# A change to a kernel

A Trainium2 kernel in raw Bass. Each change is traced through the code before it is run; then its result is given, and at the end why.

## The inputs

The reference program's inputs, by name, type and shape:

~~~text
dense_ctx: float32 [2048, 16]
ids: int32 [2048, 39]
tbl_0: float32 [1000, 32]
tbl_1: float32 [125000, 32]
tbl_2: float32 [12500, 32]
tbl_3: float32 [1250, 32]
tbl_4: float32 [1000, 32]
tbl_5: float32 [1250, 32]
tbl_6: float32 [125000, 32]
tbl_7: float32 [125000, 32]
tbl_8: float32 [1250, 32]
tbl_9: float32 [1250, 32]
tbl_10: float32 [1000, 32]
tbl_11: float32 [125000, 32]
tbl_12: float32 [1250, 32]
tbl_13: float32 [1000, 32]
tbl_14: float32 [125000, 32]
tbl_15: float32 [125000, 32]
tbl_16: float32 [1000, 32]
tbl_17: float32 [125000, 32]
tbl_18: float32 [1250, 32]
tbl_19: float32 [12500, 32]
tbl_20: float32 [1250, 32]
tbl_21: float32 [1250, 32]
tbl_22: float32 [1250, 32]
tbl_23: float32 [12500, 32]
tbl_24: float32 [12500, 32]
tbl_25: float32 [1250, 32]
tbl_26: float32 [1000, 32]
tbl_27: float32 [1250, 32]
tbl_28: float32 [1000, 32]
tbl_29: float32 [1000, 32]
tbl_30: float32 [12500, 32]
tbl_31: float32 [1250, 32]
tbl_32: float32 [12500, 32]
tbl_33: float32 [1250, 32]
tbl_34: float32 [1000, 32]
tbl_35: float32 [1000, 32]
tbl_36: float32 [1000, 32]
tbl_37: float32 [1250, 32]
tbl_38: float32 [1250, 32]
W_top1: float32 [208, 512]
b_top1: float32 [512]
W_top2: float32 [512, 256]
b_top2: float32 [256]
W_top3: float32 [256, 1]
L0_rec_W1: float32 [1521, 128]
L0_rec_W2: float32 [2496, 128]
~~~

## The kernel

This version passes the check below. Lines that stand in the diff are not repeated here, as marked.

~~~python
from contextlib import ExitStack
import concourse.bass as bass
from concourse import mybir
F32 = mybir.dt.float32
BF16 = mybir.dt.bfloat16
I32 = mybir.dt.int32
ALU = mybir.AluOpType
ACT = mybir.ActivationFunctionType
P = 128
F = 39
D = 32
Q = 4
HID = 64
FIN1 = 64
CONV2 = 128
B = 2048
TILES = B // P
PAIRS = TILES // 2
PLACES = 32
HALF = PLACES // 2
COLS = HALF * Q * D
THIRDS = 3
ROWS = THIRDS * F
PRODUCTS = [(0, 1), (1, 2), (1, 3), (0, 2), (2, 3), (0, 3)]
LAST_USE = {1: 3, 2: 5, 3: 6}
STEPS = len(PRODUCTS) + 1
LAST_AT = 64
LAST_SHIFT = LAST_AT % F
W1T = -(-F * F // P)
W1LAST = F * F - (W1T - 1) * P
FH = -(-F // 2)
GS = HID + F
GM = Q * F
GROUPS = [3, 3, 3, 3, 3, 1]
SPREAD = sum(GROUPS[:3])
ZRING = 3
AHEAD = 2
CRING = 4
DENSE = 16
T1 = 512
T2 = 256
ROTATION = [(0, 0, 0), (1, 4, 6), (3, 15, 14), (10, 20, 27)]
# ... lines 43 to 49 stand in the diff
        def sem(name):
            return ctx.enter_context(nc.semaphore(name))
        ids_tile = [sb(f"ids_tile{u}", [P, F], I32) for u in range(2)]
        emb = [sb(f"emb{u}", [P, F * D], F32) for u in range(2)]
# ... lines 54 to 60 stand in the diff
        arena = sb("arena", [P, 2 * FH * 2 * P], F32)
        gram2 = arena[:, 0:FH * 2 * P].rearrange("p (h b) -> p h b", h=FH)
        gram1 = arena[:, FH * 2 * P:2 * FH * 2 * P].rearrange("p (h b) -> p h b", h=FH)
        w_fin2 = sb("w_fin2", [P, FH, CONV2], F32)
# ... lines 65 to 71 stand in the diff
        wt3 = sb("wt3", [P, T2 // P], F32)
        bias1 = sb("bias1", [P, T1 // P], F32)
        bias2 = sb("bias2", [P, T2 // P], F32)
        y_col = sb("y_col", [P, TILES], F32)
        y_row = sb("y_row", [TILES, P], F32)
        n_fold = W1T * STEPS * P // 2
        n_w1p = W1T * 3 * HID // 2
        fold = arena[:, 0:n_fold].bitcast(BF16).rearrange("p (t c) -> p t c", t=W1T)
        w1_parts = arena[:, n_fold:n_fold + n_w1p].bitcast(BF16).rearrange("p (s t k) -> p s t k", s=3, t=W1T)
        o = n_fold + n_w1p
        w1_in = arena[:, o:o + W1T * HID].rearrange("p (t k) -> p t k", t=W1T)
        w1_rem = arena[:, o + W1T * HID:o + 2 * W1T * HID].rearrange("p (t k) -> p t k", t=W1T)
        act1 = [arena[:, u * 2048:(u + 1) * 2048].rearrange("p (m b) -> p m b", m=T1 // P) for u in range(2)]
        act2 = [arena[:, 4096 + u * 1024:4096 + (u + 1) * 1024].rearrange("p (m b) -> p m b", m=T2 // P)
                for u in range(2)]
# ... lines 87 to 95 stand in the diff
        moves_begun = sem("moves_begun")
        gathered = [sem(f"gathered{u}") for u in range(2)]
        consts_loaded = sem("consts_loaded")
        fold_loaded = sem("fold_loaded")
        w1_loaded = sem("w1_loaded")
        fin_loaded = sem("fin_loaded")
        mlp_loaded = sem("mlp_loaded")
        zeroed = sem("zeroed")
        w1_split = sem("w1_split")
        w_folded = sem("w_folded")
        w_ready = sem("w_ready")
        arena_zero = sem("arena_zero")
# ... lines 108 to 116 stand in the diff
        last_squared = sem("last_squared")
        hid_first = sem("hid_first")
        hid_steps = sem("hid_steps")
        hid_turned = sem("hid_turned")
        xdiag_ready = sem("xdiag_ready")
        gram_filled = sem("gram_filled")
        gram_out = sem("gram_out")
        fin_done = sem("fin_done")
        fin_half_out = sem("fin_half_out")
        fin_out = sem("fin_out")
        l1_done = sem("l1_done")
        l1_act = sem("l1_act")
        l1_act_v = sem("l1_act_v")
        l2_done = sem("l2_done")
        l2_act = sem("l2_act")
        y_done = sem("y_done")
        y_copied = sem("y_copied")
# ... lines 134 to 139 stand in the diff
            sp.dma_start(ids_tile[1][:, :], ids_t[1]).then_inc(ids_loaded[1], 16)
            sp.wait_ge(zeroed, 1)
            w1_hid = W1[0:(W1T - 1) * P, 0:HID].rearrange("(t p) k -> p t k", p=P)
            sp.dma_start(w1_in[:, 0:W1T - 1, :], w1_hid).then_inc(w1_loaded, 16)
            sp.dma_start(w1_in[0:W1LAST, W1T - 1, :], W1[(W1T - 1) * P:F * F, 0:HID]).then_inc(w1_loaded, 16)
            sp.dma_start(fold, fold_c).then_inc(fold_loaded, 16)
            sp.dma_start(identf[:, :], identf_c).then_inc(consts_loaded, 16)
            sp.dma_start(dense_in[:, :, :], dense.rearrange("(t p) c -> p t c", p=P)).then_inc(consts_loaded, 16)
            sp.wait_ge(zeroed, 3)
            sp.dma_start(w_fin2[:, 0:FH - 1, :],
                         W2[0:(FH - 1) * P, :].rearrange("(h p) n -> p h n", p=P)).then_inc(fin_loaded, 16)
            sp.dma_start(w_fin2[0:HID, FH - 1, :], W2[(FH - 1) * P:F * HID, :]).then_inc(fin_loaded, 16)
            w1_fin = W1[:, HID:HID + FIN1].rearrange("(i r) k -> r i k", r=F)
            for h in range(FH):
                sp.dma_start(w_fin1[0:F, h, :], w1_fin[:, 2 * h, :]).then_inc(fin_loaded, 16)
                if h < FH - 1:
                    sp.dma_start(w_fin1[64:64 + F, h, :], w1_fin[:, 2 * h + 1, :]).then_inc(fin_loaded, 16)
            with nc.allow_non_contiguous_dma(reason="a few hundred words"):
# ... lines 158 to 165 stand in the diff
                    back = STEPS * (chunk - 2) + LAST_USE[3] if u == 1 else STEPS * (chunk - 1) + LAST_USE[u - 1]
                    if not (isinstance(back, int) and back <= 0):
                        sp.wait_ge(multiplied, back)
                        sp.sem_inc(moves_begun, 1)
                    for g in range(THIRDS):
                        r = ROTATION[u][g]
                        sp.dma_start(x_moved[slot][g * F:(g + 1) * F, :],
                                     x_rows[k % 2][r:r + F, :]).then_inc(moved[slot], 16)
            def move_last(k, chunk):
                if not (isinstance(chunk, int) and chunk == 0):
                    sp.wait_ge(hid_steps, STEPS * chunk)
# ... lines 177 to 195 stand in the diff
            pair_body(PAIRS - 1, True)
            sp.wait_ge(multiplied, STEPS * 4 * PAIRS)
            sp.dma_start(wt1a[:, :], W_top1[FIN1:FIN1 + CONV2, :]).then_inc(mlp_loaded, 16)
            sp.dma_start(wt1b[0:FIN1, :], W_top1[0:FIN1, :]).then_inc(mlp_loaded, 16)
            sp.dma_start(wt1b[FIN1:FIN1 + DENSE, :],
                         W_top1[FIN1 + CONV2:FIN1 + CONV2 + DENSE, :]).then_inc(mlp_loaded, 16)
            sp.dma_start(wt2[:, :, :], W_top2.rearrange("(m p) n -> p m n", p=P)).then_inc(mlp_loaded, 16)
            sp.wait_ge(y_copied, 2)
            sp.dma_start(y_out.rearrange("(t p) c -> t (p c)", p=P), y_row[:, :]).then_inc(stored, 16)
            sp.wait_ge(stored, 16)
        @block.gpsimd
        def _(pool):
            def look_up(u):
                for f in range(F):
                    pool.indirect_dma_start(
                        out=emb[u][:, f * D:(f + 1) * D], out_offset=None, in_=tables[f],
                        in_offset=bass.IndirectOffsetOnAxis(ap=ids_tile[u][:, f:f + 1], axis=0),
                    ).then_inc(gathered[u], 16)
            for u in range(2):
                pool.wait_ge(ids_loaded[u], 16)
                look_up(u)
            with pool.Fori(0, PAIRS - 1) as p:
# ... lines 218 to 248 stand in the diff
                mm.then_inc(hid_steps, 1)
            def gram_group(k, j, chunk):
                if j == 0:
                    pe.wait_ge(hid_turned, 2 * chunk + 2)
# ... lines 253 to 295 stand in the diff
            pe.wait_ge(consts_loaded, 32)
            for t in range(TILES):
# ... lines 298 to 317 stand in the diff
                for m in range(T1 // P):
                    i = n * (T1 // P) + m
                    if i >= 4:
                        pe.wait_ge(l1_act if i % 2 == 0 else l1_act_v, (i - 4) // 2 + 1)
                    o1 = hidden[:, (i % 4) // 2, i % 2, :]
                    nc.tensor.matmul(o1, wt1a[:, m * P:(m + 1) * P], z_conv2[:, bs], start=True, stop=False)
                    nc.tensor.matmul(o1, wt1b[:, m * P:(m + 1) * P], z_rest[:, bs], start=False,
                                     stop=True).then_inc(l1_done, 1)
            def layer2(n):
                pe.wait_ge(l1_act, 2 * n + 2)
                pe.wait_ge(l1_act_v, 2 * n + 2)
                for m in range(T2 // P):
# ... lines 330 to 343 stand in the diff
            for n in range(NB):
                if n + 1 < NB:
                    layer1(n + 1)
                layer2(n)
                if n:
# ... lines 349 to 427 stand in the diff
                    act.wait_ge(l2_done, 2 * (n - 1))
                for m in range(0, T1 // P, 2):
                    i = n * (T1 // P) + m
                    act.wait_ge(l1_done, i + 1)
                    nc.scalar.activation(act1[n % 2][:, m, :], hidden[:, (i % 4) // 2, 0, :], ACT.Relu,
                                         bias=bias1[:, m:m + 1]).then_inc(l1_act, 1)
            NB = B // 512
            relu1(0)
            for n in range(NB):
                if n + 1 < NB:
                    relu1(n + 1)
                for m in range(T2 // P):
# ... lines 440 to 469 stand in the diff
                    return
                if t < 3:
# ... lines 472 to 478 stand in the diff
                def copy(u):
                    return x_moved[(3 * k + u - 1) % CRING][0:ROWS, :] if u else x_rows[k % 2][:, :]
                u, v = PRODUCTS[t]
                nc.vector.tensor_tensor(blocks[:, (6 * k + t) % ZRING, :], copy(u), copy(v),
                                        ALU.mult).then_inc(multiplied, 1)
            def turn_hidden(k, chunk):
                for kb in range(2):
                    if kb == 0:
                        dve.wait_ge(hid_first, chunk + 1)
                        if not (isinstance(chunk, int) and chunk < 4):
# ... lines 489 to 520 stand in the diff
            nc.vector.memset(xdiag[:, :, :], 0.0).then_inc(arena_zero, 1)
            dve.wait_ge(w1_loaded, 32)
            nc.vector.tensor_copy(w1_parts[:, 0], w1_in).then_inc(w1_split, 1)
            dve.wait_ge(w1_split, 1)
            nc.vector.tensor_tensor(w1_rem, w1_in, w1_parts[:, 0], ALU.subtract).then_inc(w1_split, 1)
            dve.wait_ge(w1_split, 2)
            nc.vector.tensor_copy(w1_parts[:, 1], w1_rem).then_inc(w1_split, 1)
            dve.wait_ge(w1_split, 3)
            nc.vector.tensor_tensor(w1_in, w1_rem, w1_parts[:, 1], ALU.subtract).then_inc(w1_split, 1)
# ... lines 530 to 550 stand in the diff
            with dve.Fori(1, PAIRS - 1) as p:
# ... lines 552 to 558 stand in the diff
                    dve.wait_ge(l2_done, 2 * (n - 1))
                for m in range(1, T1 // P, 2):
                    i = n * (T1 // P) + m
                    dve.wait_ge(l1_done, i + 1)
# ... lines 563 to 572 stand in the diff
    def pair(i, j, column):
        fold[i * F + j, column] = fold[j * F + i, column] = 1
    for t, (u, v) in enumerate(PRODUCTS):
        for g in range(THIRDS):
            for i in range(F):
                pair((i + ROTATION[u][g]) % F, (i + ROTATION[v][g]) % F, t * P + g * F + i)
    for i in range(F):
        pair(i, i, (STEPS - 1) * P + i)
        pair((LAST_SHIFT + i) % F, (LAST_SHIFT + i + LEFT) % F, (STEPS - 1) * P + LAST_AT + i)
    fold = np.ascontiguousarray(fold.reshape(W1T, P, STEPS * P).transpose(1, 0, 2))
    return fold, np.eye(P, dtype="float32")
def kernel(**inputs):
    import numpy as np
    import concourse.bacc as bacc
    from concourse.bass_utils import run_bass_kernel_spmd
    nc = bacc.Bacc("TRN2", target_bir_lowering=False, num_devices=1)
    fold, identf = constants()
    arrays = {n: np.ascontiguousarray(inputs[n]) for n in
              ["dense_ctx", "ids", *[f"tbl_{f}" for f in range(F)], "W_top1", "b_top1", "W_top2", "b_top2",
               "W_top3", "L0_rec_W1", "L0_rec_W2"]}
    arrays |= {"fold": fold, "identf": identf}
    arrays = {f"in_{n}": a for n, a in arrays.items()}
# ... lines 595 to 602 stand in the diff
~~~

## The check

Each version is built for the chip and then run in the instruction-level simulator with its race detector on. The run must end, and the outputs must be finite and agree with the reference within bounds. A version can fail by a data race, a semaphore race, a deadlock, NaN or inf, wrong values, a read of memory that it has not written, or a refusal by the build. The simulator fills memory that was never written with NaN and refuses most reads of bytes that still belong to an earlier tile.

## Change 1, to the kernel above

~~~diff
--- before.py
+++ after.py
@@ -43,7 +43,7 @@
 LEFT, = set(range(1, F // 2 + 1)) - {min((ROTATION[v][g] - ROTATION[u][g]) % F, (ROTATION[u][g] - ROTATION[v][g]) % F)
                                      for u, v in PRODUCTS for g in range(THIRDS)}
 def build(nc, dense, ids, tables, W_top1, b_top1, W_top2, b_top2, W_top3, W1, W2,
-          fold_c, identf_c, y_out):
+          fold_c, identf_c, turning, y_out):
     with ExitStack() as ctx:
         def sb(name, shape, dt):
             return ctx.enter_context(nc.sbuf_tensor(name, shape, dt))
@@ -54,7 +54,6 @@
         gst = [sb(f"gst{u}", [P, PLACES, GS], F32) for u in range(2)]
         x_rows = [sb(f"x_rows{u}", [ROWS, COLS], F32) for u in range(2)]
         x_moved = [sb(f"x_moved{u}", [P, COLS], F32) for u in range(CRING)]
-        x_thrice = sb("x_thrice", [P, HALF // 2, THIRDS, F], F32)
         blocks = sb("blocks", [ROWS, ZRING, COLS], F32)
         last = sb("last", [LAST_AT + F, COLS], F32)
         xdiag = sb("xdiag", [P, HALF, GM], F32)
@@ -65,7 +64,7 @@
         w_fin1 = sb("w_fin1", [P, FH, FIN1], F32)
         w_pairs = sb("w_pairs", [P, STEPS, HID], F32)
         identf = sb("identf", [P, P], F32)
-        fin_half = sb("fin_half", [FIN1, 2 * P], F32)
+        fin_half = sb("fin_half", [FIN1, P], F32)
         z_conv2 = sb("z_conv2", [P, B], F32)
         z_rest = sb("z_rest", [FIN1 + DENSE, B], F32)
         dense_in = sb("dense_in", [P, TILES, DENSE], F32)
@@ -87,9 +86,11 @@
         wt1a = x_moved[0][0:CONV2, 0:T1]
         wt1b = x_moved[0][0:FIN1 + DENSE, T1:2 * T1]
         wt2 = x_moved[0][:, 2 * T1:2 * T1 + T1 // P * T2].rearrange("p (m n) -> p m n", n=T2)
-        turned = ctx.enter_context(nc.psum_tensor("turned", [P, 1024], F32))
         hidden = ctx.enter_context(nc.psum_tensor("hidden", [P, 2, 2, 512], F32))
-        gram = ctx.enter_context(nc.psum_tensor("gram", [P, 512], F32))
+        gram = ctx.enter_context(nc.psum_tensor("gram", [P, 2, 512], F32))
+        fin = ctx.enter_context(nc.psum_tensor("fin", [P, 512], F32))
+        fin_conv2 = fin[:, 0:P]
+        fin_final1 = fin[:, P:2 * P]
         misc = ctx.enter_context(nc.psum_tensor("misc", [P, 512], F32))
         ids_loaded = [sem(f"ids_loaded{u}") for u in range(2)]
         tiles_begun = sem("tiles_begun")
@@ -108,9 +109,9 @@
         dense_turned = sem("dense_turned")
         dense_ready = sem("dense_ready")
         xt_ready = sem("xt_ready")
-        thrice_ready = sem("thrice_ready")
-        x_turned = sem("x_turned")
-        x_ready = sem("x_ready")
+        spilled = [sem(f"spilled{u}") for u in range(2)]
+        turned = [sem(f"turned{u}") for u in range(2)]
+        tripled = [sem(f"tripled{u}") for u in range(2)]
         moved = [sem(f"moved{u}") for u in range(CRING)]
         last_moved = sem("last_moved")
         multiplied = sem("multiplied")
@@ -134,6 +135,8 @@
         stored = sem("stored")
         ids_t = ids.rearrange("(t p) f -> t p f", p=P)
         block = ctx.enter_context(nc.Block())
+        def turns(k, p):
+            return 16 * (2 * p + k // 2 + 1)
         @block.sync
         def _(sp):
             sp.dma_start(ids_tile[0][:, :], ids_t[0]).then_inc(ids_loaded[0], 16)
@@ -158,8 +161,26 @@
                 sp.dma_start(wt3[:, :], W_top3.rearrange("(m p) n -> p (m n)", p=P)).then_inc(mlp_loaded, 16)
                 sp.dma_start(bias1[:, :], b_top1.rearrange("(m p) -> p m", p=P)).then_inc(mlp_loaded, 16)
                 sp.dma_start(bias2[:, :], b_top2.rearrange("(m p) -> p m", p=P)).then_inc(mlp_loaded, 16)
-            def move_copies(k, chunk):
-                sp.wait_ge(x_ready, 2 * chunk + 2)
+            def spill(u, times, wait=True):
+                sp.wait_ge(gathered[u], 16 * F * times)
+                sp.sem_inc(moves_begun, 1)
+                sp.dma_start(turning[u], emb[u][:, :]).then_inc(spilled[u], 16)
+            def turn_rows(k, chunk, p):
+                u = k // 2 % 2
+                sp.wait_ge(spilled[u], 16 * (p + 1 + k // 4))
+                if not (isinstance(chunk, int) and chunk < 2):
+                    sp.wait_ge(multiplied, STEPS * (chunk - 1))
+                    sp.wait_ge(last_squared, chunk - 1)
+                    sp.sem_inc(moves_begun, 1)
+                x_t = turning[u].rearrange("(s h) (f d) -> h f s d", h=2, d=D)
+                sp.dma_start(x_rows[k % 2][0:F, :].rearrange("f (s d) -> f s d", d=D),
+                             x_t[k % 2]).then_inc(turned[k % 2], 16)
+            def move_copies(k, chunk, p):
+                sp.wait_ge(turned[k % 2], turns(k, p))
+                for g in range(1, THIRDS):
+                    sp.dma_start(x_rows[k % 2][g * F:(g + 1) * F, :],
+                                 x_rows[k % 2][0:F, :]).then_inc(tripled[k % 2], 16)
+                sp.wait_ge(tripled[k % 2], 2 * turns(k, p))
                 sp.sem_inc(moves_begun, 1)
                 for u in range(1, 4):
                     slot = (3 * k + u - 1) % CRING
@@ -177,19 +198,31 @@
                     sp.sem_inc(moves_begun, 1)
                 r = (LAST_SHIFT + LEFT) % F
                 sp.dma_start(last[LAST_AT:LAST_AT + F, :], x_rows[k % 2][r:r + F, :]).then_inc(last_moved, 16)
+            def next_ids(u, p):
+                sp.dma_start(ids_tile[u][:, :],
+                             ids_t[bass.ds(2 * p + 2 + u, 1)].rearrange("o p f -> (o p) f")
+                             ).then_inc(ids_loaded[u], 16)
             def pair_body(p, last_pair):
-                if not last_pair:
-                    for u in range(2):
-                        sp.wait_ge(gathered[u], 16 * F * (p + 1))
-                        sp.sem_inc(moves_begun, 1)
-                        sp.dma_start(ids_tile[u][:, :],
-                                     ids_t[bass.ds(2 * p + 2 + u, 1)].rearrange("o p f -> (o p) f")
-                                     ).then_inc(ids_loaded[u], 16)
                 for k in range(4):
-                    move_last(k, 4 * p + k)
+                    chunk = 4 * p + k
+                    move_last(k, chunk)
+                    if k == 0:
+                        if not last_pair:
+                            next_ids(0, p)
+                        spill(1, p + 1)
+                        if not last_pair:
+                            next_ids(1, p)
+                    if k == 2 and not last_pair:
+                        spill(0, p + 2)
                     if not (last_pair and k == 3):
-                        move_copies(k + 1, 4 * p + k + 1)
-            move_copies(0, 0)
+                        move_copies(k + 1, chunk + 1, p)
+                    if not (last_pair and k >= 2):
+                        turn_rows(k + 2, chunk + 2, p)
+            spill(0, 1)
+            turn_rows(0, 0, 0)
+            move_copies(0, 0, 0)
+            turn_rows(1, 1, 0)
+            sp.wait_ge(arena_zero, 4)
             pair_body(0, False)
             with sp.Fori(1, PAIRS - 1) as p:
                 pair_body(p, False)
@@ -218,31 +251,24 @@
                 for u in range(2):
                     pool.wait_ge(ids_loaded[u], 16 * (p + 2))
                     pool.wait_ge(xt_ready, 2 * p + u + 1)
+                    pool.wait_ge(spilled[u], 16 * (p + 1))
                     pool.sem_inc(tiles_begun, 1)
                     look_up(u)
         @block.tensor
         def _(pe):
-            def turn_x_rows(half, chunk):
-                pe.wait_ge(thrice_ready, 2 * chunk + half + 1)
-                if half or not (isinstance(chunk, int) and chunk == 0):
-                    pe.wait_ge(x_ready, 2 * chunk + half)
-                for r in range(HALF // 2):
-                    mm = nc.tensor.transpose(turned[0:ROWS, r * P:(r + 1) * P],
-                                             x_thrice[:, r, :, :].rearrange("p g f -> p (g f)"), identf[:, :])
-                mm.then_inc(x_turned, 1)
             def hidden_step(k, t, chunk):
                 pe.wait_ge(multiplied, STEPS * chunk + t + 1)
                 if t == STEPS - 1:
                     pe.wait_ge(last_squared, chunk + 1)
                 rows = ROWS if t < STEPS - 1 else LAST_AT + F
                 block = blocks[:, (6 * k + t) % ZRING, :] if t < STEPS - 1 else last[:, :]
-                block = block.rearrange("p (r q d) -> p r q d", q=Q, d=D)
+                block = block.rearrange("p (q c) -> p q c", q=Q)
                 for kb in range(2):
                     if t == 0 and not (isinstance(chunk, int) and chunk < 2):
                         pe.wait_ge(hid_turned, 2 * chunk - 3 + kb)
                     for q in range(Q):
                         mm = nc.tensor.matmul(hidden[32 * q:32 * q + 32, k % 2, kb, :],
-                                              w_pairs[0:rows, t, kb * 32:(kb + 1) * 32], block[:, :, q, :],
+                                              w_pairs[0:rows, t, kb * 32:(kb + 1) * 32], block[:, q, :],
                                               start=(t == 0), stop=(t == STEPS - 1))
                     if t == STEPS - 1 and kb == 0:
                         mm.then_inc(hid_first, 1)
@@ -253,43 +279,50 @@
                 if j in (0, 3):
                     pe.wait_ge(xdiag_ready, 2 * chunk + 1 + j // 3)
                 group = len(GROUPS) * chunk + j
-                if not (isinstance(group, int) and group == 0):
-                    pe.wait_ge(gram_out, group)
+                if not (isinstance(group, int) and group < 2):
+                    pe.wait_ge(gram_out, group - 1)
                 for r in range(GROUPS[j]):
                     place = sum(GROUPS[:j]) + r
-                    mm = nc.tensor.matmul(gram[0:GS, r * GM:(r + 1) * GM],
-                                          gst[k // 2][:, (k % 2) * HALF + place, 0:GS],
+                    mm = nc.tensor.matmul(gram[0:GS, j % 2, r * GM:(r + 1) * GM],
+                                          gst[k // 2][:, 2 * place + k % 2, 0:GS],
                                           xdiag[:, place, :], start=True, stop=True)
                 mm.then_inc(gram_filled, 1)
-            def final_sums(pair):
-                pe.wait_ge(gram_out, 4 * len(GROUPS) * (pair + 1))
-                for h in range(FH):
-                    mm = nc.tensor.matmul(misc[:, 0:2 * P], w_fin2[:, h, :], gram2[:, h, :],
-                                          start=(h == 0), stop=(h == FH - 1))
-                for h in range(FH):
-                    c = h % 2
-                    mm = nc.tensor.matmul(misc[64 * c:64 * c + 64, 2 * P:4 * P], w_fin1[0:64 + F, h, :],
-                                          gram1[0:64 + F, h, :], start=(h < 2), stop=(h >= FH - 2))
-                mm.then_inc(fin_done, 1)
-            def pair_body(p, first, last_pair):
+            def final_sums(t, parity, tile):
+                if t == 0:
+                    pe.wait_ge(gram_out, 2 * len(GROUPS) * (tile + 1))
+                    if not (isinstance(tile, int) and tile == 0):
+                        pe.wait_ge(fin_out, 2 * tile)
+                cols = slice(parity * P, (parity + 1) * P)
+                for n in range(2 * FH * t // STEPS, 2 * FH * (t + 1) // STEPS):
+                    h = n % FH
+                    if n < FH:
+                        mm = nc.tensor.matmul(fin_conv2, w_fin2[:, h, :], gram2[:, h, cols],
+                                              start=(h == 0), stop=(h == FH - 1))
+                    else:
+                        c = h % 2
+                        mm = nc.tensor.matmul(fin_final1[64 * c:64 * c + 64, :], w_fin1[0:64 + F, h, :],
+                                              gram1[0:64 + F, h, cols], start=(h < 2), stop=(h >= FH - 2))
+                if t == STEPS - 1:
+                    mm.then_inc(fin_done, 1)
+            def pair_body(p, first):
                 for k in range(4):
                     chunk = 4 * p + k
                     for t in range(STEPS):
                         hidden_step(k, t, chunk)
-                        if t < len(GROUPS) and (k or not first):
-                            gram_group((k - 1) % 4, t, chunk - 1)
-                        if t in (1, 2) and not (last_pair and k == 3):
-                            turn_x_rows(t - 1, chunk + 1)
-                        if t == STEPS - 1 and k == 0 and not first:
-                            final_sums(p - 1)
-                        if t == 2 and k == 1 and not first:
-                            pe.wait_ge(fin_out, 2 * p)
+                        if t and (k or not first):
+                            gram_group((k - 1) % 4, t - 1, chunk - 1)
+                        if k == 1 and not first:
+                            final_sums(t, 1, 2 * p - 1)
+                        if k == 3:
+                            if first and t == 0:
+                                pe.wait_ge(fin_loaded, 16 * (2 + F))
+                            final_sums(t, 0, 2 * p)
             pe.wait_ge(w1_split, 5)
             pe.wait_ge(fold_loaded, 16)
             for m in range(STEPS):
                 for s in range(3):
                     for r in range(W1T):
-                        mm = nc.tensor.matmul(gram[:, m * HID:(m + 1) * HID], fold[:, r, m * P:(m + 1) * P],
+                        mm = nc.tensor.matmul(misc[:, m * HID:(m + 1) * HID], fold[:, r, m * P:(m + 1) * P],
                                               w1_parts[:, s, r, :], start=(s == 0 and r == 0),
                                               stop=(s == 2 and r == W1T - 1))
             mm.then_inc(w_folded, 1)
@@ -298,20 +331,17 @@
                 mm = nc.tensor.transpose(hidden[0:DENSE, t // 8, t // 4 % 2, (t % 4) * P:(t % 4 + 1) * P],
                                          dense_in[:, t, :], identf[:, :])
             mm.then_inc(dense_turned, 1)
-            turn_x_rows(0, 0)
-            turn_x_rows(1, 0)
             pe.wait_ge(dense_ready, 1)
             pe.wait_ge(w_ready, 1)
-            pair_body(0, True, False)
-            pe.wait_ge(fin_loaded, 16 * (2 + F))
-            with pe.Fori(1, PAIRS - 1) as p:
-                pair_body(p, False, False)
-            pair_body(PAIRS - 1, False, True)
+            pair_body(0, True)
+            with pe.Fori(1, PAIRS) as p:
+                pair_body(p, False)
             for j in range(len(GROUPS)):
                 gram_group(3, j, 4 * PAIRS - 1)
-            final_sums(PAIRS - 1)
+            for t in range(STEPS):
+                final_sums(t, 1, TILES - 1)
             pe.wait_ge(mlp_loaded, 16 * 7)
-            pe.wait_ge(fin_out, 2 * PAIRS)
+            pe.wait_ge(fin_out, 2 * TILES)
             NB = B // 512
             def layer1(n):
                 bs = slice(n * 512, (n + 1) * 512)
@@ -330,14 +360,14 @@
                     if n:
                         pe.wait_ge(l2_act, 2 * (n - 1) + m + 1)
                     for c in range(T1 // P):
-                        mm = nc.tensor.matmul(turned[:, m * 512:(m + 1) * 512], wt2[:, c, m * P:(m + 1) * P], act1[n % 2][:, c, :],
+                        mm = nc.tensor.matmul(gram[:, m, :], wt2[:, c, m * P:(m + 1) * P], act1[n % 2][:, c, :],
                                               start=(c == 0), stop=(c == T1 // P - 1))
                     mm.then_inc(l2_done, 1)
             def layer3(n):
                 pe.wait_ge(l2_act, 2 * n + 2)
                 for t in range(4):
                     for c in range(T2 // P):
-                        mm = nc.tensor.matmul(gram[:, 4 * n + t:4 * n + t + 1], act2[n % 2][:, c, t * P:(t + 1) * P],
+                        mm = nc.tensor.matmul(misc[:, 4 * n + t:4 * n + t + 1], act2[n % 2][:, c, t * P:(t + 1) * P],
                                               wt3[:, c:c + 1], start=(c == 0), stop=(c == T2 // P - 1))
                 mm.then_inc(y_done, 1)
             layer1(0)
@@ -349,79 +379,63 @@
                     layer3(n - 1)
             layer3(NB - 1)
             pe.wait_ge(y_copied, 1)
-            nc.tensor.transpose(misc[0:TILES, 0:P], y_col[:, :], identf[:, :]).then_inc(y_done, 1)
+            nc.tensor.transpose(fin[0:TILES, 0:P], y_col[:, :], identf[:, :]).then_inc(y_done, 1)
         @block.scalar
         def _(act):
-            def copy_x_rows(k, half, chunk):
-                act.wait_ge(x_turned, 2 * chunk + half + 1)
-                if half == 0 and not (isinstance(chunk, int) and chunk < 2):
-                    act.wait_ge(multiplied, STEPS * (chunk - 1))
-                    act.wait_ge(last_squared, chunk - 1)
-                nc.scalar.activation(x_rows[k % 2][:, half * 1024:(half + 1) * 1024], turned[0:ROWS, :],
-                                     ACT.Copy).then_inc(x_ready, 1)
-            def square_last(k, chunk):
-                act.wait_ge(x_ready, 2 * chunk + 2)
+            def square_last(k, chunk, p):
+                act.wait_ge(turned[k % 2], turns(k, p))
                 if not (isinstance(chunk, int) and chunk == 0):
                     act.wait_ge(hid_steps, STEPS * chunk)
                 nc.scalar.activation(last[0:F, :], x_rows[k % 2][0:F, :], ACT.Square).then_inc(last_squared, 1)
-            def spread_x(k, part, chunk):
+            def spread_x(k, part, chunk, tile):
                 places = slice(0, SPREAD) if part == 0 else slice(SPREAD, HALF)
                 if part == 0 and k % 2 == 0:
-                    act.wait_ge(xt_ready, tile_of(chunk) + 1)
+                    act.wait_ge(xt_ready, tile + 1)
                 if not (isinstance(chunk, int) and chunk == 0):
                     act.wait_ge(gram_filled, len(GROUPS) * (chunk - 1) + 3 * (part + 1))
-                r0 = (k % 2) * HALF
                 for q in range(Q):
                     rows = slice(32 * q, 32 * q + 32)
                     op = nc.scalar.activation(
                         xdiag[rows, places, q * F:(q + 1) * F],
-                        gst[k // 2][rows, r0 + places.start:r0 + places.stop, HID:GS], ACT.Copy)
+                        gst[k // 2][rows, 2 * places.start + k % 2:2 * places.stop:2, HID:GS], ACT.Copy)
                 op.then_inc(xdiag_ready, 1)
-            def gram_copy(k, j, chunk):
+            def gram_copy(k, j, chunk, tile):
                 act.wait_ge(gram_filled, len(GROUPS) * chunk + j + 1)
-                if k == 0 and j == 0 and not (isinstance(chunk, int) and chunk == 0):
-                    act.wait_ge(fin_done, pair_now[0])
+                if k % 2 == 0 and j == 0 and not (isinstance(tile, int) and tile < 2):
+                    act.wait_ge(fin_done, tile - 1)
                 n = GROUPS[j] * Q
                 col = k * HALF * Q + sum(GROUPS[:j]) * Q
-                g = gram[:, 0:n * F].rearrange("p (b i) -> p i b", i=F)
+                g = gram[:, j % 2, 0:n * F].rearrange("p (b i) -> p i b", i=F)
                 nc.scalar.activation(gram2[0:HID, :, col:col + n], g[0:HID, 0::2, :], ACT.Copy)
                 nc.scalar.activation(gram2[HID:P, 0:FH - 1, col:col + n], g[0:HID, 1::2, :], ACT.Copy)
                 nc.scalar.activation(gram1[0:F, :, col:col + n], g[HID:GS, 0::2, :], ACT.Copy)
                 nc.scalar.activation(gram1[64:64 + F, 0:FH - 1, col:col + n], g[HID:GS, 1::2, :],
                                      ACT.Copy).then_inc(gram_out, 1)
-            def fin_half_copy(pair):
-                act.wait_ge(fin_done, pair + 1)
-                nc.scalar.activation(fin_half[:, :], misc[64:128, 2 * P:4 * P], ACT.Copy).then_inc(fin_half_out, 1)
-            pair_now = [0]
-            def tile_of(chunk):
-                return 2 * pair_now[0] + tile_in_pair[0]
-            tile_in_pair = [0]
-            def pair_body(p, first, last_pair):
-                pair_now[0] = p
+            def fin_half_copy(tile):
+                act.wait_ge(fin_done, tile + 1)
+                nc.scalar.activation(fin_half[:, :], fin_final1[64:128, :], ACT.Copy).then_inc(fin_half_out, 1)
+            def pair_body(p, first):
                 for k in range(4):
-                    tile_in_pair[0] = k // 2
                     chunk = 4 * p + k
                     for t in range(STEPS):
                         if t == 0:
-                            square_last(k, chunk)
-                        if t < len(GROUPS) and (k or not first):
-                            gram_copy((k - 1) % 4, t, chunk - 1)
-                        if t in (1, 2) and not (last_pair and k == 3):
-                            copy_x_rows(k + 1, t - 1, chunk + 1)
-                        if t in (2, 5):
-                            spread_x(k, t // 3, chunk)
-                        if t == STEPS - 1 and k == 0 and not first:
-                            fin_half_copy(p - 1)
-            copy_x_rows(0, 0, 0)
-            copy_x_rows(0, 1, 0)
+                            square_last(k, chunk, p)
+                            if k == 0 and not first:
+                                fin_half_copy(2 * p - 2)
+                            if k == 2 and not first:
+                                fin_half_copy(2 * p - 1)
+                        elif k or not first:
+                            gram_copy((k - 1) % 4, t - 1, chunk - 1, 2 * p + (k - 1) // 2)
+                        if t in (4, 6):
+                            spread_x(k, t // 2 - 2, chunk, 2 * p + k // 2)
             act.wait_ge(arena_zero, 4)
-            pair_body(0, True, False)
-            with act.Fori(1, PAIRS - 1) as p:
-                pair_body(p, False, False)
-            pair_body(PAIRS - 1, False, True)
+            pair_body(0, True)
+            with act.Fori(1, PAIRS) as p:
+                pair_body(p, False)
+            fin_half_copy(TILES - 2)
             for j in range(len(GROUPS)):
-                gram_copy(3, j, 4 * PAIRS - 1)
-            fin_half_copy(PAIRS - 1)
+                gram_copy(3, j, 4 * PAIRS - 1, TILES - 1)
+            fin_half_copy(TILES - 1)
             act.wait_ge(mlp_loaded, 16 * 7)
             def relu1(n):
                 if n >= 2:
@@ -440,30 +454,19 @@
                     act.wait_ge(l2_done, 2 * n + m + 1)
                     if n >= 2:
                         act.wait_ge(y_done, n - 1)
-                    nc.scalar.activation(act2[n % 2][:, m, :], turned[:, m * 512:(m + 1) * 512], ACT.Relu,
+                    nc.scalar.activation(act2[n % 2][:, m, :], gram[:, m, :], ACT.Relu,
                                          bias=bias2[:, m:m + 1]).then_inc(l2_act, 1)
         @block.vector
         def _(dve):
-            pair_now = [0]
             def turn_x(tile, u, times):
                 dve.wait_ge(gathered[u], 16 * F * times)
                 if not (isinstance(tile, int) and tile < 2):
                     dve.wait_ge(gram_filled, 2 * len(GROUPS) * (tile - 1))
                 nc.vector.transpose(gst[u][:, :, HID:GS].rearrange("p r f -> p f r"),
                                     emb[u][:, :].rearrange("p (f d) -> p f d", d=D)).then_inc(xt_ready, 1)
-            def thrice(k, half, chunk):
-                if half == 0 and k % 2 == 0:
-                    dve.wait_ge(xt_ready, xt_count[0])
-                if half or not (isinstance(chunk, int) and chunk == 0):
-                    dve.wait_ge(x_turned, 2 * chunk + half)
-                r0 = (k % 2) * HALF + half * (HALF // 2)
-                x8 = gst[k // 2 % 2][:, r0:r0 + HALF // 2, HID:GS]
-                nc.vector.tensor_copy(x_thrice[:, :, :, :],
-                                      x8.unsqueeze(2).to_broadcast([P, HALF // 2, THIRDS, F])).then_inc(thrice_ready, 1)
             def multiply(k, t, chunk, p):
                 if t == STEPS - 1:
                     dve.wait_ge(last_moved, 16 * (chunk + 1))
-                    dve.wait_ge(x_ready, 2 * chunk + 2)
                     rows = slice(LAST_AT, LAST_AT + F)
                     nc.vector.tensor_tensor(last[rows, :], x_rows[k % 2][rows, :], last[rows, :],
                                             ALU.mult).then_inc(multiplied, 1)
@@ -472,7 +475,7 @@
                     n = 3 * k + t
                     dve.wait_ge(moved[n % CRING], 16 * THIRDS * (3 * p + n // CRING + 1))
                 if t == 0:
-                    dve.wait_ge(x_ready, 2 * chunk + 2)
+                    dve.wait_ge(tripled[k % 2], 2 * turns(k, p))
                 if not (isinstance(chunk, int) and 6 * chunk + t < ZRING):
                     back = STEPS * chunk + t - ZRING + 1 if t >= ZRING else STEPS * (chunk - 1) + t + 6 - ZRING + 1
                     dve.wait_ge(hid_steps, back)
@@ -489,32 +492,27 @@
                             dve.wait_ge(gram_filled, len(GROUPS) * (chunk - 3))
                     else:
                         dve.wait_ge(hid_steps, STEPS * (chunk + 1))
-                    r0 = (k % 2) * HALF
-                    nc.vector.transpose(gst[k // 2][:, r0:r0 + HALF, kb * 32:(kb + 1) * 32],
+                    nc.vector.transpose(gst[k // 2][:, k % 2::2, kb * 32:(kb + 1) * 32],
                                         hidden[:, k % 2, kb, :].rearrange("p (r d) -> p r d", d=D)).then_inc(hid_turned, 1)
-            def final_copy(pair):
-                dve.wait_ge(fin_half_out, pair + 1)
-                cols = bass.ds(pair * 2 * P, 2 * P)
-                nc.vector.tensor_tensor(z_rest[0:FIN1, cols], misc[0:FIN1, 2 * P:4 * P], fin_half[:, :],
+            def final_copy(tile):
+                dve.wait_ge(fin_half_out, tile + 1)
+                cols = bass.ds(tile * P, P)
+                nc.vector.tensor_tensor(z_rest[0:FIN1, cols], fin_final1[0:FIN1, :], fin_half[:, :],
                                         ALU.add).then_inc(fin_out, 1)
-                nc.vector.tensor_scalar(z_conv2[:, cols], misc[:, 0:2 * P], 1.0, None, ALU.mult).then_inc(fin_out, 1)
-            xt_count = [1]
+                nc.vector.tensor_scalar(z_conv2[:, cols], fin_conv2, 1.0, None, ALU.mult).then_inc(fin_out, 1)
             def pair_body(p, first, last_pair):
                 for k in range(4):
                     chunk = 4 * p + k
                     for t in range(STEPS):
-                        kk, tt = (k, t + AHEAD) if t + AHEAD < STEPS else (k + 1, t + AHEAD - STEPS)
                         if t == 0 and (k or not first):
                             turn_hidden((k - 1) % 4, chunk - 1)
-                        if t == 0 and k % 2 and not (last_pair and k == 3):
-                            turn_x(2 * p + (k + 1) // 2, (k + 1) // 2 % 2, p + 1 + (k == 3))
-                            xt_count[0] = 2 * p + (k + 1) // 2 + 1
-                        if t in (0, 1) and not (last_pair and k == 3):
-                            thrice(k + 1, t, chunk + 1)
+                        kk, tt = (k, t + AHEAD) if t + AHEAD < STEPS else (k + 1, t + AHEAD - STEPS)
                         if not (last_pair and kk == 4):
                             multiply(kk, tt, 4 * p + kk, p)
-                        if t == STEPS - 1 and k == 0 and not first:
-                            final_copy(p - 1)
+                        if t == 0 and k % 2 == 0:
+                            turn_x(2 * p + k // 2, k // 2, p + 1)
+                        if t == 1 and k % 2 == 0 and not first:
+                            final_copy(2 * p - 2 + k // 2)
             nc.vector.memset(w1_in[96:P, W1T - 1, :], 0.0).then_inc(zeroed, 1)
             nc.vector.memset(w_fin2[:, FH - 1, :], 0.0).then_inc(zeroed, 1)
             nc.vector.memset(w_fin1[:, :, :], 0.0).then_inc(zeroed, 1)
@@ -530,21 +528,18 @@
             dve.wait_ge(w1_split, 4)
             nc.vector.tensor_copy(w1_parts[:, 2], w1_in).then_inc(w1_split, 1)
             dve.wait_ge(w_folded, 1)
-            nc.vector.tensor_copy(w_pairs[:, :, :], gram[:, 0:STEPS * HID].rearrange("p (m k) -> p m k", k=HID)
+            nc.vector.tensor_copy(w_pairs[:, :, :], misc[:, 0:STEPS * HID].rearrange("p (m k) -> p m k", k=HID)
                                   ).then_inc(w_ready, 1)
             dve.wait_ge(dense_turned, 1)
             for t in range(TILES):
                 op = nc.vector.tensor_copy(
-                    z_rest[FIN1:FIN1 + DENSE, t * P:(t + 1) * P].rearrange("p (r q) -> p q r", q=Q),
-                    hidden[0:DENSE, t // 8, t // 4 % 2, (t % 4) * P:(t % 4 + 1) * P].rearrange("p (q r) -> p q r", q=Q))
+                    z_rest[FIN1:FIN1 + DENSE, t * P:(t + 1) * P].rearrange("p (h r q) -> p q r h", h=2, q=Q),
+                    hidden[0:DENSE, t // 8, t // 4 % 2, (t % 4) * P:(t % 4 + 1) * P].rearrange("p (q r h) -> p q r h", q=Q, h=2))
             op.then_inc(dense_ready, 1)
             dve.wait_ge(w1_split, 5)
             nc.vector.memset(arena[:, 0:FH * 2 * P], 0.0).then_inc(arena_zero, 1)
             nc.vector.memset(arena[:, FH * 2 * P:2 * FH * 2 * P], 0.0).then_inc(arena_zero, 1)
             nc.vector.memset(last[:, :], 0.0).then_inc(arena_zero, 1)
-            turn_x(0, 0, 1)
-            thrice(0, 0, 0)
-            thrice(0, 1, 0)
             for t in range(AHEAD):
                 multiply(0, t, 0, 0)
             pair_body(0, True, False)
@@ -552,7 +547,8 @@
                 pair_body(p, False, False)
             pair_body(PAIRS - 1, False, True)
             turn_hidden(3, 4 * PAIRS - 1)
-            final_copy(PAIRS - 1)
+            final_copy(TILES - 2)
+            final_copy(TILES - 1)
             dve.wait_ge(mlp_loaded, 16 * 7)
             for n in range(B // 512):
                 if n >= 2:
@@ -563,10 +559,10 @@
                     nc.vector.tensor_scalar(act1[n % 2][:, m, :], hidden[:, (i % 4) // 2, 1, :],
                                             bias1[:, m:m + 1], 0.0, ALU.add, ALU.max).then_inc(l1_act_v, 1)
             dve.wait_ge(y_done, B // 512)
-            nc.vector.tensor_copy(y_col[:, :], gram[:, 0:TILES]).then_inc(y_copied, 1)
+            nc.vector.tensor_copy(y_col[:, :], misc[:, 0:TILES]).then_inc(y_copied, 1)
             dve.wait_ge(y_done, B // 512 + 1)
-            nc.vector.tensor_copy(y_row[:, :].rearrange("t (q r) -> t q r", q=Q),
-                                  misc[0:TILES, 0:P].rearrange("t (r q) -> t q r", q=Q)).then_inc(y_copied, 1)
+            nc.vector.tensor_copy(y_row[:, :].rearrange("t (q r h) -> t q r h", q=Q, h=2),
+                                  fin[0:TILES, 0:P].rearrange("t (h r q) -> t q r h", h=2, q=Q)).then_inc(y_copied, 1)
 def constants():
     import numpy as np
     fold = np.zeros((W1T * P, STEPS * P), "bfloat16")
@@ -595,8 +591,9 @@
     d = {n: nc.dram_tensor(n, a.shape, mybir.dt.from_np(a.dtype), kind="ExternalInput").ap()
          for n, a in arrays.items()}
     y = nc.dram_tensor("out_y", (B, 1), F32, kind="ExternalOutput").ap()
+    turning = nc.dram_tensor("turning", (2, P, F * D), F32, kind="Internal").ap()
     build(nc, d["in_dense_ctx"], d["in_ids"], [d[f"in_tbl_{f}"] for f in range(F)], d["in_W_top1"], d["in_b_top1"],
           d["in_W_top2"], d["in_b_top2"], d["in_W_top3"], d["in_L0_rec_W1"], d["in_L0_rec_W2"],
-          d["in_fold"], d["in_identf"], y)
+          d["in_fold"], d["in_identf"], turning, y)
     r = run_bass_kernel_spmd(nc, [arrays], core_ids=[0])
     return r.results[0]["out_y"]
~~~

### Trace

1. Hunks in order.
 - `build` gains the DRAM argument `turning`. `x_thrice` goes and `fin_half` shrinks to [64, 128].
 - PSUM: `turned` (2 banks) goes, `gram` grows to 2 banks, `fin` (1 bank) is new. `spilled`, `turned` and `tripled` replace `thrice_ready`, `x_turned` and `x_ready`.
 - SP: `spill`, `turn_rows`, a new head of `move_copies`, `next_ids`, a reordered `pair_body`, a wait on `arena_zero`.
 - Pool: a wait on `spilled`.
 - PE: no x transposes, block view `(q c)`, `gram_group` on bank `j % 2`, `final_sums` per tile in seven parts, fold and layer 3 in `misc`, layer 2 in `gram`, last transpose in `fin`.
 - ACT: no x copies; new waits, places `2r + k%2`, per-tile half copy.
 - DVE: no `thrice`, later `turn_x`, per-tile `final_copy`, new dense and y permutations.
 - Host: `turning` is (2, P, F*D), Internal.

2. Space. PSUM is hidden 4 + gram 2 + fin 1 + misc 1 = 8 banks of 2 KiB, exactly the size. SBUF shrinks by 3744 + 512 bytes. The largest gram group is 3*156 = 468 columns, and the fold uses 7*64 = 448 of `misc`. Both fit a bank.

3. Layout. `"(s h) (f d) -> h f s d"` puts batch b = 2s+h of half h at column s*32+d. PE splits columns as q = s//16, place r = s%16, so b = 32q+2r+h. The 32x32 `turn_x` puts b' = 2r+h at place b' in quadrant q, and `gst[k // 2][:, k % 2::2, ...]` writes hidden rows to place 2r+h. These match. `spread_x` with k odd takes 1:18:2 (9 places) and 19:32:2 (7 places), matching SPREAD = 9 and 7. `gram_group` reads `2 * place + k % 2`.

4. Output order. `col = k*HALF*Q + sum*Q` gives (h r q) inside a tile. The dense copy maps (q r h) to (h r q), and the y copy maps it back. 2*16*4 = 128, and both sides have one partition dim and three free dims. Values agree.

5. `turning` reuse. Is `spill(0, p+2)` ordered after the reads by `turn_rows` of chunks 4p and 4p+1? `move_copies(1)` in the same pair waited for `turned[1]`, and chunk 4p was waited for earlier. `spill(1, p+2)` follows `move_copies(3)`, which waited for chunk 4p+3. Reads after the write wait for `spilled[u]`: k=2 and 3 at 16(p+1), k=4 and 5 at 16(p+2). The Trainium skill (DMA: Bandwidth & Descriptors) says only the full completion count orders dependent DMAs, and these waits are full.

6. Counts. `turns(k,p)`: p=0 gives 16, 16, 32, 32, then k=4 gives 48, which is chunk 4 as the third increment of `turned[0]`. `tripled` gets two DMAs per chunk, so double is right. The last pair ends with `turn_rows(3)` and `move_copies(3)`; `turned` reaches 256 on each, as turns(3,7) = 16*16.

7. `x_rows` reuse. `turn_rows` for chunk c waits `multiplied >= 7(c-1)` and `last_squared >= c-1`, so every multiply and square of c-2 is done. Those multiplies waited for `moved` and `last_moved`, so the DMAs that read the rows have landed. The tripling DMAs follow the `turned` wait. The multiply at t=6 lost its `x_ready` wait, but the same queue waited for `tripled` at t=0.

8. emb and ids. Pool waits for both `xt_ready >= 2p+u+1` and `spilled[u] >= 16(p+1)` before regathering. `next_ids(0,p)` lost its own wait; `spill(0, p+1)` earlier on SP waited for `gathered[0] >= 16*F*(p+1)`. `next_ids(1,p)` stands directly after that wait in `spill(1, p+1)`.

9. Does SP hang at k=2 on `gathered[0]` for p+2? Pool iteration p needs `ids_loaded[0]` from k=0, `xt_ready` 2p+1 from DVE at chunk 4p, and `spilled[0]` 16(p+1). None depends on `move_copies(3)`. DVE `turn_x` at k=2 needs `gathered[1]`, which SP itself passed at k=0. The round closes without a cycle.

10. `turn_rows(k+2)` needs all seven multiplies of chunk 4p+k before SP reaches `move_last(k+1)`. Those need `last_moved` for this chunk, issued already, and its moved copies. `square_last` needs `hid_steps` of earlier chunks only. It advances.

11. Gram banks. Group g waits `gram_out >= g-1`, so g-2 of the same bank has been copied. Six groups per chunk keep the parity. PE fills one bank while ACT reads the other. The spread at t=4 and t=6 waits for groups 0–2 and 3–5 of chunk-1, which PE issues at t=1..6.

12. Final sums. n runs 0..39 over seven parts. Conv2 (n < 20) ends before final1 starts. Do the starts at h=0 and h=1 clear each other? They write partitions 0–63 and 64–127; the Trainium skill (PSUM) puts the clearing on bank x quadrant, so these are independent, and the conv2 data stays. Tile 2p at k=3 waits `gram_out >= 12(2p+1)`, filled by ACT at k=2, t=6. Tile 2p-1 at k=1 waits 24p, filled at k=0, t=6.

13. Fin reuse. PE waits `fin_out >= 2*tile`. Tile 1: 2, tile 2: 4, tile 15: 30. DVE copies tile 2p-2 at k=0 and 2p-1 at k=2, after ACT's half copy at t=0 of the same k. `fin_half` is rewritten only after `fin_done` of the next tile, which followed `fin_out`. `gram_copy` waits `fin_done >= tile-1` before overwriting the same parity. In the tail ACT copies tile 14 before its last gram copies, so PE's wait for 30 can pass.

14. Start. `last` and the arena are zeroed before SP's `move_last(0)` by `sp.wait_ge(arena_zero, 4)`: xdiag, two arena halves, `last` make 4. The DVE path to it, through PE's `w_folded` and `dense_turned`, needs only loads issued before. `fin_loaded` is waited at 16*41, equal to 2 + 20 + 19 DMAs.

15. MLP. `misc` was last read before `w_ready`; `gram` is free at `gram_out` 192; `fin` at `fin_out` 32. `final_copy` has one PSUM input, legal for VectorE.

16. A form to note: inside `Fori`, the older code puts `sp.sem_inc(moves_begun, 1)` between a loop-valued wait and a DMA. The new `sp.wait_ge(turned[k % 2], turns(k, p))` is followed by a DMA directly. Semantically the queue still waits. Whether the builder dislikes that form is not shown; the Trainium skill does not say.

17. Weighing. No unordered access, bad count or layout mismatch was found. The riskiest new access is the reuse of `turning[0]` by `spill(0, p + 2)`, closed by `sp.wait_ge(turned[k % 2], turns(k, p))` in `move_copies(1)`. The forecast is a pass, with the remaining doubt on the form in step 16.

Verdict before the run: it passes the check (chance of passing: 73 in 100).

### Result

The version passed the check.

## Why change 1 passed

A near version failed with a data race:

~~~text
RaceCondition: Single-core race (core 0)
WRITE(last) without proper synchronization with prior op WRITE(last) which is DVE instruction #29, but this WRITE is only synchronized with DVE instructions through #3. The current op is SDMA packets on HWDGE queue of SP (qSPDynamicHW) engines 0,1,2,3,4,5,6,7,8,9,10,11,12 (#65 on engine 0).
Prior Instruction I-3075 : DVE Memset out=[dt.float32@last_set:[[2048, 103], [1, 2048]]] mode=Const constant=0  update:S[arena_zero]++1
[cut]
~~~

From that version to this one:

~~~diff
--- before.py
+++ after.py
@@ -223,4 +223,5 @@
             move_copies(0, 0, 0)
             turn_rows(1, 1, 0)
+            sp.wait_ge(arena_zero, 4)
             pair_body(0, False)
             with sp.Fori(1, PAIRS - 1) as p:
@@ -294,6 +295,6 @@
                 cols = slice(parity * P, (parity + 1) * P)
                 for n in range(2 * FH * t // STEPS, 2 * FH * (t + 1) // STEPS):
-                    h = n // 2
-                    if n % 2 == 0:
+                    h = n % FH
+                    if n < FH:
                         mm = nc.tensor.matmul(fin_conv2, w_fin2[:, h, :], gram2[:, h, cols],
                                               start=(h == 0), stop=(h == FH - 1))
@@ -413,6 +414,4 @@
             def fin_half_copy(tile):
                 act.wait_ge(fin_done, tile + 1)
-                if not (isinstance(tile, int) and tile == 0):
-                    act.wait_ge(fin_out, 2 * tile - 1)
                 nc.scalar.activation(fin_half[:, :], fin_final1[64:128, :], ACT.Copy).then_inc(fin_half_out, 1)
             def pair_body(p, first):
~~~

`move_last(0)` writes `last[LAST_AT:LAST_AT + F, :]` by DMA. For chunk 0 it skips its `hid_steps` wait, so something else must put it after DVE's `nc.vector.memset(last[:, :], 0.0)`. In the old kernel `move_copies(0, 0)` waited for `x_ready` 2. That came through ACT's copy, PE's transposes and `thrice(0, …)`, which DVE issued after the memsets. The change removes that chain: `spill`, `turned` and `tripled` involve only DMAs.

The near version lacks `sp.wait_ge(arena_zero, 4)`. Its message names the DVE memset of `last` that updates `arena_zero`, against an SP write on engines 0 to 12. That is 13 engines, the largest divisor of 39 partitions up to 16, so likely the `move_last` DMA. SP was ordered with DVE only through #3, matching `sp.wait_ge(zeroed, 3)`. The memset of `last` gives the fourth `arena_zero` increment, so the new wait covers it. The rule comes from the message: a DVE write and a later write by an SP DMA to the same bytes need synchronization between them.

The near version also differed in `h = n // 2`. By the PSUM page, the `fin_final1` starts would clear bits of the open `fin_conv2` group in the shared bank. Its run does not show this. `if n < FH` finishes one group first. The dropped `fin_out` wait in `fin_half_copy` is redundant: PE waits for `fin_out >= 2*tile` before the sums that raise `fin_done`.

On a chip. No chip run of this version is shown, and a pass in the simulator leaves that open.

The trace in hindsight. The forecast was right. Step 14 decided it, with its four `arena_zero` increments before `move_last(0)`; step 12 rightly closed the shared `fin` bank. Step 17 called `turning[0]` the riskiest access, while the near run broke at `last`. One false step: step 10, "`square_last` needs `hid_steps` of earlier chunks only"; it also waits for `turned[k % 2]`, already issued by SP. Step 10 also left out the multiplies' own `hid_steps` waits, so its progress argument was incomplete; the run ended. The multiply and move lines on which steps 7 and 10 lean are all printed, partly in the kernel and partly in the diff. The pass settles step 16's doubt about a loop-valued wait directly before a DMA.

To carry over. When a change replaces a compute chain feeding a DMA queue with DMA-only steps, list the initial memsets that the old chain ordered and find the wait that now puts each before that queue's first write to the same bytes.
